# A change to a kernel

A Trainium2 kernel in raw Bass. Each change is traced through the code before it is run; then its result is given, and at the end why.

## The inputs

From the reference program:

~~~python
kernel_name = 'mk_adj_resnorm_d2_adj_r2_9e34f1'
~~~

The reference program's inputs, by name, type and shape:

~~~text
x: float32 [4096, 256]
adj: float32 [4096, 4096]
L0_gnn_Wks: float32 [8, 256, 64]
L0_gnn_Wqs: float32 [8, 256, 64]
L0_gnn_Wvs: float32 [8, 256, 64]
L0_gnn_Wo: float32 [8, 64, 256]
L1_gnn_W_neigh: float32 [256, 256]
L1_gnn_b_neigh: float32 [256]
L1_gnn_W_self: float32 [256, 256]
L1_gnn_b_self: float32 [256]
~~~

## The kernel

This version passes the check below. Parts that the changes do not touch are left out, as marked.

~~~python
from contextlib import ExitStack
import concourse.bass as bass
from concourse import mybir
P = 128
CHUNK = 1024
SUB = 512
LN_EPS = 1e-5
DEG_EPS = 1e-5
MASK_VAL = 1e16
IDENTITY_BIAS = 0.01
LOWEST = -3.0e38
ALU = mybir.AluOpType
ACT = mybir.ActivationFunctionType
AX = mybir.AxisListType
F32 = mybir.dt.float32
F16 = mybir.dt.float16
def gnn_two_layers(nc, x, adj, Wks, Wqs, Wvs, Wo, W_neigh, b_neigh, W_self, b_self, out):
    N, D = x.shape
    H, _, KD = Wks.shape
    T = N // P
    DC = D // P
    NC = N // CHUNK
# ... lines 23 to 27 left out
    Q_HEADS = (3, 4, 7)
    assert 2 * KD == P and D == 2 * P and NC == 4 and NS == 8 and H == 8
    scratch = nc.dram_tensor("x_plus_attention", [N, D], F32, kind="Internal").ap()
    with ExitStack() as ctx:
        def sb(name, shape, dt):
            return ctx.enter_context(nc.sbuf_tensor(name, shape, dt))
        def sem(name):
            return ctx.enter_context(nc.semaphore(name))
# ... lines 36 to 38 left out
        mask = sb("mask", [P, 2, N], F32)
# ... lines 40 to 42 left out
        wq = sb("wq", [P, DC, H, KD], F32)
        wreg = sb("wreg", [P, H, D], F32)
        x_tile = sb("x_tile", [P, D], F32)
        xT_tile = sb("xT_tile", [P, DC, P], F32)
        y_tile = sb("y_tile", [P, D], F32)
# ... lines 48 to 51 left out
        ident = sb("ident", [P, P], F32)
        y_stat = sb("y_stat", [P, 6], F32)
        y_mean_var = sb("y_mean_var", [P, 2], F32)
        mean_var = sb("mean_var", [P, T, 2], F32)
        chunk_max = sb("chunk_max", [P, 2, NC], F32)
        neg_max = sb("neg_max", [P, 2], F32)
        chunk_sum = sb("chunk_sum", [P, 2, NC], F32)
        row_sum = sb("row_sum", [P, 1], F32)
        inv_sum = sb("inv_sum", [P, 1], F32)
        landing, addmask = mask[:, 0, :], mask[:, 1, :]
        vflat = vstack[:, :, :, :].rearrange("p h t k -> p (h t k)")
        x_all = vflat[:, 0:2 * T * D].bitcast(F32).rearrange("p (t d) -> p t d", d=D)
        k_pair = vflat[:, 2 * T * D:2 * T * D + 4 * N].rearrange(
            "p (i s n) -> p i s n", i=2, s=2)
        xT_all = prob
        wflat = wreg[:, :, :].rearrange("p h d -> p (h d)")
        wk = wflat[:, 0:DC * H * KD].rearrange("p (c h k) -> p c h k", c=DC, h=H)
        wv = wflat[:, DC * H * KD:2 * DC * H * KD].rearrange("p (c h k) -> p c h k", c=DC, h=H)
# ... lines 70 to 76 stand in the diff
        def carve(first, *shape):
            n = 1
            for s in shape:
                n *= s
# ... lines 81 to 95 stand in the diff
        inv_deg = [carve(5956 + i, 1) for i in range(2)]
        stats1 = [carve(5960 + 8 * i, 6) for i in range(2)]
        mean_var1 = [carve(5976 + 2 * i, 2) for i in range(2)]
        std1 = [carve(5980 + i, 1) for i in range(2)]
# ... lines 100 to 105 stand in the diff
        turn_ps = [banks[:, 4 + i, :] for i in range(3)]
        av_ps = banks[:, 7, 0:2 * P]
        def bank_of(h, use):
            before = sum(q < h for q in Q_HEADS)
            late = int(h in Q_HEADS)
            place = {"project": 4, "queries": 5}.get(use)
            if place is None:
                place = use if use < 4 else use + 1 + late
            return turn_ps[((NS + 1) * h + before + place) % 3]
        assert (H * (NS + 1) + len(Q_HEADS)) % 3 == 0
        x_loaded = [sem(f"x_loaded_{i}") for i in range(4)]
        wkv_loaded, wq_loaded, wo_loaded = sem("wkv_loaded"), sem("wq_loaded"), sem("wo_loaded")
        xtile_loaded, adj_loaded, y_stored = sem("xtile_loaded"), sem("adj_loaded"), sem("y_stored")
        const_ready, const_step = sem("const_ready"), sem("const_step")
        xT_filled, xT_emptied = sem("xT_filled"), sem("xT_emptied")
        kv_filled, kv_hi, kv_lo = sem("kv_filled"), sem("kv_hi"), sem("kv_lo")
        k_spread = [sem(f"k_spread_{i}") for i in range(2)]
        q_spread = [sem(f"q_spread_{i}") for i in range(2)]
        scores_ready, masked_ready, neg_max_ready = (
            sem("scores_ready"), sem("masked_ready"), sem("neg_max_ready"))
        exp_ready, transposed = sem("exp_ready"), sem("transposed")
        hi_ready, lo_ready, av_done = sem("hi_ready"), sem("lo_ready"), sem("av_done")
        parts_ready, head_ready, projected, y_added = (
            sem("parts_ready"), sem("head_ready"), sem("projected"), sem("y_added"))
        sum_ready, inv_ready = sem("sum_ready"), sem("inv_ready")
        xT_made, xT_ready = sem("xT_made"), sem("xT_ready")
        q_made, q_hi_ready, q_lo_ready = sem("q_made"), sem("q_hi_ready"), sem("q_lo_ready")
        pool_step, mask_ready = sem("pool_step"), sem("mask_ready")
        y_loaded = [sem(f"y_loaded_{i}") for i in range(4)]
        y_last_loaded, w1_loaded = sem("y_last_loaded"), sem("w1_loaded")
        adj1_loaded = [sem(f"adj1_loaded_{i}") for i in range(2)]
        out_stored = [sem(f"out_stored_{i}") for i in range(2)]
        mv_kept = sem("mv_kept")
# ... lines 139 to 155 stand in the diff
        scratch_rows = scratch.rearrange("(t p) d -> t p d", p=P)
        out_rows = out.rearrange("(t p) d -> t p d", p=P)
        block = ctx.enter_context(nc.Block())
        def wait_apart(eng, semaphore, value):
            eng.wait_ge(semaphore, value)
            eng.nop(nofuse=True)
        @block.sync
        def _(sp):
            for i in range(4):
                sp.dma_start(x_all[:, i * T // 4:(i + 1) * T // 4, :],
                             x[i * N // 4:(i + 1) * N // 4, :].rearrange("(t p) d -> p t d", p=P)
                             ).then_inc(x_loaded[i], 16)
            for c in range(DC):
                sp.dma_start(wk[:, c], Wks[:, c * P:(c + 1) * P, :].rearrange("h p k -> p h k")
                             ).then_inc(wkv_loaded, 16)
                sp.dma_start(wv[:, c], Wvs[:, c * P:(c + 1) * P, :].rearrange("h p k -> p h k")
                             ).then_inc(wkv_loaded, 16)
                sp.dma_start(wq[:, c], Wqs[:, c * P:(c + 1) * P, :].rearrange("h p k -> p h k")
                             ).then_inc(wq_loaded, 16)
            sp.dma_start(x_tile[:, :], x_rows[0]).then_inc(xtile_loaded, 16)
            sp.dma_start(landing, adj_rows[0]).then_inc(adj_loaded, 16)
            def spread_q(t, part):
                sp.wait_ge(q_lo_ready, 2 * t + part + 1)
                even = slice(part * HH, (part + 1) * HH, 2)
                odd = slice(part * HH + 1, (part + 1) * HH, 2)
                for q in (q_hi, q_lo):
                    for half in range(2):
                        sp.dma_start(q[half * KD:(half + 1) * KD, odd, :], q[KD:P, even, :]
                                     ).then_inc(q_spread[part], 16)
                sp.wait_ge(q_spread[part], 96 * t + 64)
                for q in (q_hi, q_lo):
                    sp.dma_start(q[KD:P, even, :], q[0:KD, even, :]).then_inc(q_spread[part], 16)
            for part in range(2):
                spread_q(0, part)
            for j in range(H // 2):
                for s, ready in enumerate((kv_hi, kv_lo)):
                    sp.wait_ge(ready, (j + 1) * NS)
                    for e in range(2):
                        sp.dma_start(kstack[s * KD:(s + 1) * KD, 2 * j + e, :],
                                     k_pair[e * KD:(e + 1) * KD, j % 2, s, :]).then_inc(k_spread[j % 2], 16)
            sp.wait_ge(kv_filled, H // 2 * NS + T)
            for half in range(2):
                sp.dma_start(wreg[half * KD:(half + 1) * KD], Wo.rearrange("h k o -> k h o")
                             ).then_inc(wo_loaded, 16)
            def next_tile(t):
                sp.wait_ge(mask_ready, t * NC + NC)
                sp.dma_start(landing, adj_rows[t + 1]).then_inc(adj_loaded, 16)
            def store_tile(t):
                sp.wait_ge(y_added, t * H + H)
                sp.dma_start(scratch_rows[t], y_tile[:, :]).then_inc(y_stored, 16)
            def next_x(t):
                sp.wait_ge(y_added, t * H + 1)
                sp.dma_start(x_tile[:, :], x_rows[t + 1]).then_inc(xtile_loaded, 16)
# ... lines 209 to 214 left out
            with sp.Fori(1, T - 1) as t:
# ... lines 216 to 220 left out
            sp.wait_ge(transposed, (T * H - 1) * NS)
            for i, (w, b) in enumerate(((W_self, b_self), (W_neigh, b_neigh))):
                sp.dma_start(w_raw[i], w.rearrange("(c p) f -> p c f", p=P)).then_inc(w1_loaded, 16)
                sp.dma_start(bias_bc[i], b.rearrange("(a f) -> a f", a=1).broadcast_to([P, D])
                             ).then_inc(w1_loaded, 16)
            sp.wait_ge(scores_ready, T * H * NC)
            sp.wait_ge(y_stored, 16 * (T - 1))
            for i in range(4):
                a, b = i * T // 4, min((i + 1) * T // 4, T - 1)
                sp.dma_start(h32[:, a:b, :], scratch[a * P:b * P, :].rearrange("(t p) d -> p t d", p=P)
                             ).then_inc(y_loaded[i], 16)
            sp.wait_ge(mask_ready, T * NC)
            sp.dma_start(mask[:, 0, :], adj_rows[0]).then_inc(adj1_loaded[0], 16)
            store_tile(T - 1)
            sp.wait_ge(y_stored, 16 * T)
            sp.dma_start(h32[:, T - 1, :], scratch_rows[T - 1]).then_inc(y_last_loaded, 16)
            sp.wait_ge(masked_ready, T * H * NC)
# ... lines 238 to 244 stand in the diff
                    sp.wait_ge(out_ready, 2 * t2 + i + 1)
                    sp.dma_start(out_rows[2 * t2 + i], o_tile[i]).then_inc(out_stored[i], 16)
            next_adj(0)
            with sp.Fori(1, T // 2 - 1) as t2:
                next_adj(t2)
                store_out(t2 - 1)
            store_out(T // 2 - 2)
            store_out(T // 2 - 1)
            for i in range(2):
                sp.wait_ge(out_stored[i], 16 * (T // 2))
        @block.gpsimd
        def _(pool):
            pool.memset(ident[:, :], 0.0).then_inc(const_step, 1)
            pool.wait_ge(const_step, 1)
            pool.affine_select(out=ident[:, :], in_=ident[:, :], compare_op=ALU.not_equal, fill=1.0,
                               base=0, pattern=[[-1, P]], channel_multiplier=1).then_inc(const_ready, 1)
            pool.wait_ge(const_ready, 1)
            POOL_STEPS = NC + 5
            def prepare_mask(t, c):
                cols = slice(c * CHUNK, (c + 1) * CHUNK)
                if c == 0:
                    wait_apart(pool, adj_loaded, 16 * t + 16)
                pool.tensor_scalar(landing[:, cols], landing[:, cols], -1.0, None, ALU.add
                                   ).then_inc(pool_step, 1)
            def mask_diagonal(t):
                base = POOL_STEPS * t + NC
                here = bass.ds(t * P, P)
                pool.wait_ge(pool_step, base)
                pool.tensor_copy(diag[:, :], mask[:, 0, here]).then_inc(pool_step, 1)
                wait_apart(pool, pool_step, base + 1)
                pool.tensor_scalar(diag_pos[:, :], diag[:, :], 0.0, IDENTITY_BIAS / MASK_VAL,
                                   ALU.max, ALU.add).then_inc(pool_step, 1)
                pool.wait_ge(pool_step, base + 2)
                pool.tensor_tensor(diag_pos[:, :], diag_pos[:, :], ident[:, :], ALU.mult
# ... lines 279 to 282 left out
                pool.tensor_tensor(mask[:, 0, here], diag[:, :], diag_pos[:, :], ALU.add
                                   ).then_inc(pool_step, 1)
            def write_mask(t, c):
                if c == 0:
                    wait_apart(pool, pool_step, POOL_STEPS * (t + 1))
                cols = slice(c * CHUNK, (c + 1) * CHUNK)
                pool.tensor_scalar(addmask[:, cols], landing[:, cols], MASK_VAL, None, ALU.mult
                                   ).then_inc(mask_ready, 1)
            for c in range(NC):
# ... lines 292 to 295 left out
            with pool.Fori(0, T - 1) as t:
# ... lines 297 to 299 left out
                for c in range(NC):
                    wait_apart(pool, masked_ready, (t * H + H - 1) * NC + c + 1)
                    write_mask(t + 1, c)
        @block.tensor
        def _(pe):
            def make_xT(t):
                bank = bank_of(Q_HEADS[0], "queries")
                pe.wait_ge(xtile_loaded, 16 * t + 16)
                for c in range(DC):
                    mm = pe.transpose(bank[:, c * P:(c + 1) * P], x_tile[:, c * P:(c + 1) * P], ident[:, :])
                mm.then_inc(xT_made, 1)
            def make_q(t, part):
                bank = bank_of(Q_HEADS[1 + part], "queries")
                pe.wait_ge(xT_ready, t + 1)
                for j in range(HH // 2):
                    h = part * HH + 2 * j
                    for c in range(DC):
                        mm = pe.matmul(bank[:, j * P:(j + 1) * P],
# ... lines 318 to 320 left out
                mm.then_inc(q_made, 1)
            pe.wait_ge(const_ready, 1)
            for n in range(DC * T // BS):
# ... lines 324 to 327 left out
                for b in range(BS):
                    blk = n * BS + b
                    mm = pe.transpose(banks[:, n % 8, b * P:(b + 1) * P],
                                      x_all[:, blk % T, (blk // T) * P:(blk // T + 1) * P], ident[:, :])
                mm.then_inc(xT_filled, 1)
            pe.wait_ge(xT_emptied, DC * T // BS)
            pe.wait_ge(wq_loaded, 16 * DC)
# ... lines 335 to 338 left out
            pe.wait_ge(wkv_loaded, 16 * 2 * DC)
            n = 0
            for j in range(H // 2):
                for m in range(NS):
                    if n >= 8:
                        pe.wait_ge(kv_lo, n - 7)
                    for c in range(DC):
                        mm = pe.matmul(banks[:, n % 8, :],
# ... lines 347 to 349 left out
                    mm.then_inc(kv_filled, 1)
                    n += 1
            for t in range(T):
                pe.wait_ge(kv_lo, n - 7)
                for c in range(DC):
                    mm = pe.matmul(banks[:, n % 8, :], xT_all[:, c, t * P:(t + 1) * P],
                                   wv[:, c].rearrange("p h k -> p (h k)"),
                                   start=(c == 0), stop=(c == DC - 1))
                mm.then_inc(kv_filled, 1)
# ... lines 359 to 362 left out
            def scores(g, h, c, t):
                if c == 0 and h % HH == 0:
                    pe.wait_ge(q_spread[h // HH], 96 * (t + 1))
                if not (isinstance(g, int) and g == 0 and c < 2):
                    pe.wait_ge(masked_ready, g * NC + c - 1)
                for part, q in enumerate((q_hi, q_lo)):
                    for b in range(CHUNK // SUB):
                        mm = pe.matmul(score_ps[c % 2][:, b, :], q[:, h, :],
                                       kstack[:, h, c * CHUNK + b * SUB:c * CHUNK + (b + 1) * SUB],
                                       start=(part == 0), stop=(part == 1), skip_group_check=True)
                mm.then_inc(scores_ready, 1)
            def turn(g, h, s):
                if s % 2 == 0:
                    pe.wait_ge(exp_ready, g * NC + s // 2 + 1)
                bank = bank_of(h, s)
                for b in range(BS):
                    m = s * BS + b
                    mm = pe.transpose(bank[:, b * P:(b + 1) * P], prob[:, h % 2, m * P:(m + 1) * P],
                                      ident[:, :])
                mm.then_inc(transposed, 1)
            def values(g, h, s):
                pe.wait_ge(lo_ready, g * NS + s + 1)
                for b in range(BS):
                    m = s * BS + b
                    mm = pe.matmul(av_ps, vstack[:, h, m, :],
                                   probT[:, s % NPT, b].rearrange("p s q -> p (s q)"),
                                   start=(m == 0), stop=(m == T - 1))
                mm.then_inc(av_done, 1)
            def project(g, h):
                pe.wait_ge(head_ready, g + 1)
                mm = pe.matmul(bank_of((h + 1) % H, "project")[:, 0:D], head_out[:, :], wreg[:, h, :],
                               start=True, stop=True)
                mm.then_inc(projected, 1)
# ... lines 396 to 398 left out
            def tile(t, first=False, last=False):
                for h in range(H):
# ... lines 401 to 403 left out
                    before = not (first and h == 0)
# ... lines 405 to 419 left out
                    if before:
                        pe.wait_ge(parts_ready, g)
                    values(g, h, 0)
                    values(g, h, 1)
                    if before:
                        project(g - 1, ph)
# ... lines 426 to 428 left out
                    if late:
                        if not last:
# ... lines 431 to 436 left out
                    values(g, h, 2)
                    if late:
                        pe.wait_ge(y_added, g)
# ... lines 440 to 444 left out
                    values(g, h, 3)
                    if not late:
                        if before:
                            pe.wait_ge(y_added, g)
                    elif not last:
# ... lines 450 to 452 left out
                            pe.wait_ge(q_lo_ready, 2 * t + 2 + Q_HEADS.index(h))
                    turn(g, h, 6)
                    values(g, h, 4)
                    turn(g, h, 7)
                    nh2, nt2 = (h + 2, t) if h < H - 2 else (h + 2 - H, t + 1)
                    if not (last and h >= H - 2):
                        scores(g + 2, nh2, 0, nt2)
                    values(g, h, 5)
            tile(0, first=True)
# ... lines 462 to 471 stand in the diff
                    for o in range(2):
# ... lines 473 to 479 stand in the diff
                    if t >= 2:
                        pe.wait_ge(hT_ready, t - 1)
                    for c in range(DC):
                        mm = pe.transpose(banks[:, 2 + t % 2, c * P:(c + 1) * P],
                                          h32[:, t, c * P:(c + 1) * P], ident[:, :])
                    mm.then_inc(hT_made, 1)
# ... lines 486 to 500 stand in the diff
                for b in range(8):
                    m = 8 * k + b
                    mm = pe.transpose(bank[:, b * P:(b + 1) * P], adj16[i][:, m * P:(m + 1) * P],
                                      ident16[:, :])
                mm.then_inc(adjT_made, 1)
            def aggregate(t, i, k):
                pe.wait_ge(adjT_by_act if k % 2 == 0 else adjT_by_dve, 2 * t + k // 2 + 1)
# ... lines 508 to 555 stand in the diff
                act.wait_ge(xT_filled, n + 1)
                blk = n * BS
                act.activation(xT_all[:, blk // T, (blk % T) * P:(blk % T + BS) * P], banks[:, n % 8, :],
                               ACT.Copy).then_inc(xT_emptied, 1)
            def copy_xT(t):
                act.wait_ge(xT_made, t + 1)
                act.activation(xT_tile[:, :, :].rearrange("p c q -> p (c q)"),
                               bank_of(Q_HEADS[0], "queries")[:, 0:D], ACT.Copy).then_inc(xT_ready, 1)
            def high_q(t, part):
                act.wait_ge(q_made, 2 * t + part + 1)
                act.activation(q_hi[:, part * HH:(part + 1) * HH:2, :],
                               bank_of(Q_HEADS[1 + part], "queries")[:, 0:2 * P].rearrange(
                                   "p (j q) -> p j q", j=2), ACT.Copy, scale=SCALE).then_inc(q_hi_ready, 1)
# ... lines 569 to 572 left out
            for j in range(H // 2):
                for m in range(NS):
# ... lines 575 to 577 left out
                    act.activation(k_pair[:, j % 2, 0, m * SUB:(m + 1) * SUB], banks[:, n % 8, :], ACT.Copy
# ... lines 579 to 582 left out
            for t in range(T):
                act.wait_ge(kv_filled, n + 1)
                act.activation(vstack[:, :, t, 0:KD], banks[:, n % 8, :].rearrange("p (h k) -> p h k", h=H),
                               ACT.Copy).then_inc(kv_hi, 1)
                n += 1
            def exps(g, h, c):
                if c == 0:
                    act.wait_ge(neg_max_ready, g + 1)
                cols = prob[:, h % 2, c * CHUNK:(c + 1) * CHUNK]
                act.activation(cols, cols, ACT.Exp, bias=neg_max[:, h % 2:h % 2 + 1],
                               accum_out=chunk_sum[:, h % 2, c:c + 1]).then_inc(exp_ready, 1)
            def high(g, h, s):
                act.wait_ge(transposed, g * NS + s + 1)
                act.activation(probT[:, s % NPT, :, 0, :], bank_of(h, s).rearrange("p (b q) -> p b q", b=BS),
                               ACT.Copy).then_inc(hi_ready, 1)
            def take_parts(g):
                act.wait_ge(av_done, g * NS + NS)
                act.activation(head_parts[:, :, :].rearrange("p s q -> p (s q)"), av_ps, ACT.Copy
                               ).then_inc(parts_ready, 1)
            exps(0, 0, 0)
            def tile(t, first=False, last=False):
                for h in range(H):
# ... lines 605 to 608 left out
                    if not (first and h == 0):
                        take_parts(g - 1)
# ... lines 611 to 614 left out
                    if h in Q_HEADS and not last:
                        if h == Q_HEADS[0]:
                            copy_xT(t + 1)
                        else:
                            high_q(t + 1, Q_HEADS.index(h) - 1)
                    high(g, h, 4)
                    high(g, h, 5)
                    high(g, h, 6)
                    if not (last and h == H - 1):
                        exps(g + 1, h + 1, 0)
                    high(g, h, 7)
            tile(0, first=True)
# ... lines 627 to 653 stand in the diff
                act.wait_ge(adjT_made, 4 * t + k + 1)
                if not (isinstance(t, int) and t < 2):
                    act.wait_ge(agg_done, t - 1)
                act.activation(adjT[i][:, 8 * k * P:8 * (k + 1) * P], banks[:, k, :].bitcast(F16), ACT.Copy
                               ).then_inc(adjT_by_act, 1)
            def scale_low(t, i):
                act.wait_ge(agg_done, t + 1)
# ... lines 661 to 677 stand in the diff
                    more = not (last and i == 1)
                    before = not (first and i == 0)
                    if before:
# ... lines 681 to 688 stand in the diff
                        convert(t + 2, i, t2 + 1)
                    if before:
                        deviation(t - 1, 1 - i)
            pair(0, first=True)
            with act.Fori(1, T // 2 - 1) as t2:
# ... lines 694 to 700 stand in the diff
            def low_q(t, part):
                dve.wait_ge(q_hi_ready, 2 * t + part + 1)
                even = slice(part * HH, (part + 1) * HH, 2)
                dve.scalar_tensor_tensor(out=q_lo[:, even, :],
                                         in0=bank_of(Q_HEADS[1 + part], "queries")[:, 0:2 * P].rearrange(
                                             "p (j q) -> p j q", j=2), scalar=SCALE, in1=q_hi[:, even, :],
                                         op0=ALU.mult, op1=ALU.subtract).then_inc(q_lo_ready, 1)
            low_q(0, 0)
            low_q(0, 1)
            n = 0
            for j in range(H // 2):
                for m in range(NS):
                    dve.wait_ge(kv_hi, n + 1)
                    cols = slice(m * SUB, (m + 1) * SUB)
                    dve.tensor_tensor(k_pair[:, j % 2, 1, cols], banks[:, n % 8, :], k_pair[:, j % 2, 0, cols],
                                      ALU.subtract).then_inc(kv_lo, 1)
                    n += 1
            for t in range(T):
                dve.wait_ge(kv_hi, n + 1)
                dve.tensor_tensor(vstack[:, :, t, KD:P], banks[:, n % 8, :].rearrange("p (h k) -> p h k", h=H),
                                  vstack[:, :, t, 0:KD], ALU.subtract).then_inc(kv_lo, 1)
                n += 1
            def y_stats(t):
                dve.wait_ge(y_added, t * H + H)
                dve.bn_stats(y_stat[:, :], y_tile[:, :]).then_inc(stats_ready, 1)
            def y_aggr(t):
                wait_apart(dve, stats_ready, t + 1)
                dve.bn_aggr(y_mean_var[:, :], y_stat[:, :]).then_inc(mv_ready, 1)
            def y_keep(t):
                wait_apart(dve, mv_ready, t + 1)
                dve.tensor_copy(mean_var[:, bass.ds(t, 1), :].rearrange("p t s -> p (t s)"), y_mean_var[:, :]
                                ).then_inc(mv_kept, 1)
            def add_mask(g, h, c, t):
                if h == 0:
                    wait_apart(dve, mask_ready, t * NC + c + 1)
                wait_apart(dve, scores_ready, g * NC + c + 1)
                cols = slice(c * CHUNK, (c + 1) * CHUNK)
                dve.tensor_tensor_reduce(prob[:, h % 2, cols],
                                         score_ps[c % 2].rearrange("p b n -> p (b n)"), addmask[:, cols],
                                         1.0, LOWEST, ALU.add, ALU.max,
                                         chunk_max[:, h % 2, c:c + 1]).then_inc(masked_ready, 1)
            def max_of_row(g, h):
                dve.wait_ge(masked_ready, g * NC + NC)
                dve.tensor_reduce(neg_max[:, h % 2:h % 2 + 1], chunk_max[:, h % 2, :], AX.X, ALU.max,
                                  negate=True).then_inc(neg_max_ready, 1)
            def low(g, h, s):
                dve.wait_ge(hi_ready, g * NS + s + 1)
                dve.tensor_tensor(probT[:, s % NPT, :, 1, :], bank_of(h, s).rearrange("p (b q) -> p b q", b=BS),
                                  probT[:, s % NPT, :, 0, :], ALU.subtract).then_inc(lo_ready, 1)
            def add_parts(g):
                dve.wait_ge(parts_ready, g + 1)
                dve.tensor_tensor(head_out[:, :], head_parts[:, 0, :], head_parts[:, 1, :], ALU.add
                                  ).then_inc(head_ready, 1)
            def sum_row(g, h):
                dve.wait_ge(exp_ready, g * NC + NC)
                dve.tensor_reduce(row_sum[:, :], chunk_sum[:, h % 2, :], AX.X, ALU.add).then_inc(sum_ready, 1)
            def invert_sum(g):
                dve.wait_ge(sum_ready, g + 1)
                dve.reciprocal(inv_sum[:, :], row_sum[:, :]).then_inc(inv_ready, 1)
            def add_head(g, h, t):
                dve.wait_ge(projected, g + 1)
                dve.wait_ge(inv_ready, g + 1)
                if h > 0:
                    dve.wait_ge(y_added, g)
                else:
                    dve.wait_ge(xtile_loaded, 16 * t + 16)
                    if not (isinstance(t, int) and t == 0):
                        dve.wait_ge(y_stored, 16 * t)
                dve.scalar_tensor_tensor(out=y_tile[:, :], in0=bank_of((h + 1) % H, "project")[:, 0:D],
                                         scalar=inv_sum[:, 0:1],
                                         in1=x_tile[:, :] if h == 0 else y_tile[:, :],
                                         op0=ALU.mult, op1=ALU.add).then_inc(y_added, 1)
            for c in range(NC):
                add_mask(0, 0, c, 0)
            max_of_row(0, 0)
            def tile(t, first=False, last=False):
                for h in range(H):
                    g = t * H + h
                    ahead = not (last and h == H - 1)
# ... lines 780 to 784 left out
                    if not (first and h == 0):
                        add_parts(g - 1)
# ... lines 787 to 790 left out
                    if h in Q_HEADS:
                        add_head(g - 1, (h - 1) % H, t)
                    if ahead:
                        add_mask(g + 1, nh, 2, nt)
                    if h not in Q_HEADS and not (first and h == 0):
                        add_head(g - 1, (h - 1) % H, t)
                    sum_row(g, h)
                    if h in Q_HEADS[1:] and not last:
                        low_q(t + 1, Q_HEADS.index(h) - 1)
                    if not first and h == 0:
                        y_stats(t - 1)
                    low(g, h, 4)
                    if not first and h == 0:
                        y_aggr(t - 1)
                    invert_sum(g)
                    if ahead:
                        add_mask(g + 1, nh, 3, nt)
                        max_of_row(g + 1, nh)
                    low(g, h, 5)
                    if not first and h == 0:
                        y_keep(t - 1)
                    low(g, h, 6)
                    low(g, h, 7)
            tile(0, first=True)
# ... lines 815 to 854 stand in the diff
            def empty_adj(t, i, k):
                dve.wait_ge(adjT_made, 4 * t + k + 1)
                if not (isinstance(t, int) and t < 2):
                    dve.wait_ge(agg_done, t - 1)
                dve.tensor_copy(adjT[i][:, 8 * k * P:8 * (k + 1) * P], banks[:, k, :].bitcast(F16)
# ... lines 860 to 870 stand in the diff
                dve.wait_ge(z_step, 4 * t + 2)
                dve.bn_stats(stats1[i], z[i]).then_inc(z_step, 1)
                wait_apart(dve, z_step, 4 * t + 3)
                dve.bn_aggr(mean_var1[i], stats1[i]).then_inc(z_step, 1)
# ... lines 875 to 881 stand in the diff
                                  ALU.subtract, ALU.mult).then_inc(out_ready, 1)
            degree(0, 0)
            empty_adj(0, 0, 1)
            empty_adj(0, 0, 3)
            def pair(t2, first=False, last=False):
                for i in range(2):
                    t = 2 * t2 + i
                    more = not (last and i == 1)
                    if not (first and i == 0):
                        neighbours(t - 1, 1 - i)
                    if more:
# ... lines 893 to 895 left out
                    if not (first and i == 0):
                        add_and_relu(t - 1, 1 - i)
                        normalise(t - 1, 1 - i, t2 - 1 + i)
            pair(0, first=True)
            with dve.Fori(1, T // 2 - 1) as t2:
                pair(t2)
            pair(T // 2 - 1, last=True)
# ... lines 903 to 926 left out
~~~

## The check

Each version is built for the chip and then run in the instruction-level simulator with its race detector on. The run must end, and the outputs must be finite and agree with the reference within bounds. A version can fail by a data race, a semaphore race, a deadlock, NaN or inf, wrong values, a read of memory that it has not written, or a refusal by the build. The simulator fills memory that was never written with NaN and refuses most reads of bytes that still belong to an earlier tile.

## Change 1, to the kernel above

~~~diff
--- before.py
+++ after.py
@@ -70,7 +70,7 @@
         kflat = kstack[:, :, :].rearrange("p h n -> p (h n)")
         h32 = kflat[:, 0:2 * T * D].bitcast(F32).rearrange("p (t d) -> p t d", d=D)
         self_term = kflat[:, 2 * T * D:4 * T * D].bitcast(F32).rearrange("p (t d) -> p t d", d=D)
-        hsplit = vflat[:, 0:2 * T * D].rearrange("p (t s d) -> p t s d", t=T, s=2)
+        gsplit = vflat[:, 0:2 * T * D].rearrange("p (t s d) -> p t s d", t=T, s=2)
         adj16 = [vflat[:, 2 * T * D + i * N:2 * T * D + (i + 1) * N] for i in range(2)]
         adjT = [vflat[:, 2 * T * D + (2 + i) * N:2 * T * D + (3 + i) * N] for i in range(2)]
         pflat = prob[:, :, :].rearrange("p a n -> p (a n)")
@@ -81,15 +81,14 @@
             v = pflat[:, first:first + n]
             return v if len(shape) == 1 else v.rearrange("p (a b) -> p a b", a=shape[0])
         w_raw = [carve(0, 2, D), carve(512, 2, D)]
-        wT = [carve(1024, DC, D), carve(1536, DC, D)]
+        wT = carve(1024, DC, 2 * D)
         bias_bc = [carve(2048, D), carve(2304, D)]
         bias_sum = carve(2560, D)
         hT = [carve(2816 + i * D, DC, P) for i in range(2)]
         std_all = carve(3328, T)
         inv_std_all = carve(3360, T)
         agg_lo = [carve(3392 + i * D, D) for i in range(2)]
-        h_neigh = [carve(3904 + i * D, D) for i in range(2)]
-        hnT = [carve(4416 + i * D, DC, P) for i in range(2)]
+        neigh = [carve(3904 + i * D, D) for i in range(2)]
         z = [carve(4928 + i * D, D) for i in range(2)]
         o_tile = [carve(5440 + i * D, D) for i in range(2)]
         deg = [carve(5952 + i, 1) for i in range(2)]
@@ -100,6 +99,7 @@
         inv_std1 = [carve(5984 + i, 1) for i in range(2)]
         eps_col = carve(5988, 1)
         deg_raw = [carve(5990 + i, 1) for i in range(2)]
+        deg_part = [carve(5992 + NC * i, NC) for i in range(2)]
         ident16 = carve(6016, P // 2).bitcast(F16)
         banks = ctx.enter_context(nc.psum_tensor("banks", [P, 8, 512], F32))
         score_ps = [banks[:, 2 * i:2 * i + 2, :] for i in range(2)]
@@ -139,17 +139,15 @@
         stats_ready, mv_ready, std_ready, inv_std_ready, normed = (
             sem("stats_ready"), sem("mv_ready"), sem("std_ready"), sem("inv_std_ready"), sem("normed"))
         eps_ready, bias_ready, ident16_ready = sem("eps_ready"), sem("bias_ready"), sem("ident16_ready")
-        h_hi_ready, h_lo_ready = sem("h_hi_ready"), sem("h_lo_ready")
+        g_hi_ready, g_lo_ready = sem("g_hi_ready"), sem("g_lo_ready")
         wT_made, wT_ready = sem("wT_made"), sem("wT_ready")
-        hT_made, hT_ready, self_made, self_ready = (
-            sem("hT_made"), sem("hT_ready"), sem("self_made"), sem("self_ready"))
+        hT_made, hT_ready, linear_made, self_ready = (
+            sem("hT_made"), sem("hT_ready"), sem("linear_made"), sem("self_ready"))
         adj16_ready, adjT_made, adjT_by_act, adjT_by_dve = (
             sem("adj16_ready"), sem("adjT_made"), sem("adjT_by_act"), sem("adjT_by_dve"))
-        agg_done, agg_lo_ready, deg_ready, inv_deg_ready, h_neigh_ready = (
-            sem("agg_done"), sem("agg_lo_ready"), sem("deg_ready"), sem("inv_deg_ready"),
-            sem("h_neigh_ready"))
-        hnT_made, hnT_ready, lin_done, z_step = (
-            sem("hnT_made"), sem("hnT_ready"), sem("lin_done"), sem("z_step"))
+        agg_done, agg_lo_ready, deg_part_ready, deg_raw_ready, inv_deg_ready, neigh_ready, z_step = (
+            sem("agg_done"), sem("agg_lo_ready"), sem("deg_part_ready"), sem("deg_raw_ready"),
+            sem("inv_deg_ready"), sem("neigh_ready"), sem("z_step"))
         std1_ready, out_ready = sem("std1_ready"), sem("out_ready")
         adj_rows = adj.rearrange("(t p) m -> t p m", p=P)
         x_rows = x.rearrange("(t p) d -> t p d", p=P)
@@ -238,7 +236,10 @@
             sp.dma_start(mask[:, 1, :], adj_rows[1]).then_inc(adj1_loaded[1], 16)
             def next_adj(t2):
                 for i in range(2):
-                    sp.wait_ge(adj16_ready, 2 * t2 + i + 1)
+                    if isinstance(t2, int) and t2 == 0:
+                        sp.wait_ge(deg_part_ready, NC * (i + 1))
+                    else:
+                        sp.wait_ge(adj16_ready, 2 * t2 + i - 1)
                     sp.dma_start(mask[:, i, :], adj_rows[2 * t2 + i + 2]).then_inc(adj1_loaded[i], 16)
             def store_out(t2):
                 for i in range(2):
@@ -462,10 +463,7 @@
             with pe.Fori(1, T - 1) as t:
                 tile(t)
             tile(T - 1, last=True)
-            values(T * H - 1, H - 1, 6)
-            values(T * H - 1, H - 1, 7)
-            project(T * H - 1, H - 1)
-            pe.wait_ge(y_added, T * H)
+            pe.wait_ge(masked_ready, T * H * NC)
             pe.wait_ge(w1_loaded, 64)
             for i in range(2):
                 for c in range(DC):
@@ -473,7 +471,11 @@
                         mm = pe.transpose(banks[:, i, c * D + o * P:c * D + (o + 1) * P],
                                           w_raw[i][:, o, c * P:(c + 1) * P], ident[:, :])
                 mm.then_inc(wT_made, 1)
+            values(T * H - 1, H - 1, 6)
+            values(T * H - 1, H - 1, 7)
+            project(T * H - 1, H - 1)
             pe.wait_ge(wT_ready, 2)
+            pe.wait_ge(y_added, T * H)
             for t in range(T + 1):
                 if t < T:
                     pe.wait_ge(normed, t + 1)
@@ -486,15 +488,18 @@
                 if t >= 1:
                     u = t - 1
                     pe.wait_ge(hT_ready, u + 1)
-                    if u >= 2:
-                        pe.wait_ge(self_ready, u - 1)
+                    if u >= 4:
+                        pe.wait_ge(g_lo_ready, u - 3)
                     for c in range(DC):
-                        mm = pe.matmul(banks[:, 4 + u % 2, 0:D], hT[u % 2][:, c, :], wT[0][:, c, :],
+                        mm = pe.matmul(banks[:, 4 + u % 4, :], hT[u % 2][:, c, :], wT[:, c, :],
                                        start=(c == 0), stop=(c == DC - 1))
-                    mm.then_inc(self_made, 1)
+                    mm.then_inc(linear_made, 1)
             def turn_adj(t, i, k):
                 if k == 0:
-                    pe.wait_ge(adj16_ready, t + 1)
+                    if isinstance(t, int) and t < 2:
+                        pe.wait_ge(deg_part_ready, NC * (t + 1))
+                    else:
+                        pe.wait_ge(adj16_ready, t - 1)
                 if not (isinstance(t, int) and t == 0):
                     pe.wait_ge(adjT_by_act if k % 2 == 0 else adjT_by_dve, 2 * t + k // 2 - 1)
                 bank = banks[:, k, :].bitcast(F16)
@@ -508,48 +513,28 @@
                 for b in range(8):
                     m = 8 * k + b
                     mm = pe.matmul(banks[:, 4 + i, :], adjT[i][:, m * P:(m + 1) * P],
-                                   hsplit[:, m].rearrange("p s d -> p (s d)"),
+                                   gsplit[:, m].rearrange("p s d -> p (s d)"),
                                    start=(m == 0), stop=(m == T - 1))
                 if k == 3:
                     mm.then_inc(agg_done, 1)
-            def turn_neigh(t, i):
-                pe.wait_ge(h_neigh_ready, t + 1)
-                for c in range(DC):
-                    mm = pe.transpose(banks[:, 6, c * P:(c + 1) * P], h_neigh[i][:, c * P:(c + 1) * P],
-                                      ident[:, :])
-                mm.then_inc(hnT_made, 1)
-            def linear(t, i):
-                pe.wait_ge(hnT_ready, t + 1)
-                for c in range(DC):
-                    mm = pe.matmul(banks[:, 7, 0:D], hnT[i][:, c, :], wT[1][:, c, :],
-                                   start=(c == 0), stop=(c == DC - 1))
-                mm.then_inc(lin_done, 1)
-            pe.wait_ge(self_ready, T)
-            pe.wait_ge(h_lo_ready, T)
+            pe.wait_ge(hT_ready, T)
             pe.wait_ge(ident16_ready, 1)
             for k in range(4):
                 turn_adj(0, 0, k)
+            pe.wait_ge(g_lo_ready, T)
             def pair(t2, first=False, last=False):
                 for i in range(2):
                     t = 2 * t2 + i
-                    more = not (last and i == 1)
-                    before = not (first and i == 0)
                     for k in range(4):
-                        if more:
+                        if not (last and i == 1):
                             turn_adj(t + 1, 1 - i, k)
-                        if k == 0 and t2 != 0 if isinstance(t2, int) else k == 0:
-                            pe.wait_ge(h_neigh_ready, t - 1)
+                        if k == 0 and not first:
+                            pe.wait_ge(neigh_ready, t - 1)
                         aggregate(t, i, k)
-                        if k == 0 and before:
-                            turn_neigh(t - 1, 1 - i)
-                        if k == 2 and before:
-                            linear(t - 1, 1 - i)
             pair(0, first=True)
             with pe.Fori(1, T // 2 - 1) as t2:
                 pair(t2)
             pair(T // 2 - 1, last=True)
-            turn_neigh(T - 1, 1)
-            linear(T - 1, 1)
         @block.scalar
         def _(act):
             for n in range(DC * T // BS):
@@ -627,27 +612,43 @@
             with act.Fori(1, T - 1) as t:
                 tile(t)
             tile(T - 1, last=True)
-            take_parts(T * H - 1)
             for i in range(2):
                 act.wait_ge(wT_made, i + 1)
-                act.activation(wT[i].rearrange("p c o -> p (c o)"), banks[:, i, :], ACT.Copy
+                act.activation(wT[:, :, i * D:(i + 1) * D],
+                               banks[:, i, :].rearrange("p (c o) -> p c o", c=DC), ACT.Copy
                                ).then_inc(wT_ready, 1)
+            take_parts(T * H - 1)
+            def deviations(first, last, kept):
+                act.wait_ge(mv_kept, kept)
+                act.activation(std_all[:, first:last], mean_var[:, first:last, 1], ACT.Sqrt, bias=eps_col
+                               ).then_inc(std_ready, 1)
+            def convert_chunk(i, c):
+                if c == 0:
+                    act.wait_ge(adj1_loaded[i], 16)
+                cols = slice(c * CHUNK, (c + 1) * CHUNK)
+                act.activation(adj16[i][:, cols], mask[:, i, cols], ACT.Copy,
+                               accum_out=deg_part[i][:, c:c + 1]).then_inc(deg_part_ready, 1)
             act.wait_ge(eps_ready, 1)
-            act.wait_ge(mv_kept, T)
-            act.activation(std_all, mean_var[:, :, 1], ACT.Sqrt, bias=eps_col).then_inc(std_ready, 1)
-            for t in range(T):
-                act.wait_ge(normed, t + 1)
-                act.activation(hsplit[:, t, 0, :], h32[:, t, :], ACT.Copy).then_inc(h_hi_ready, 1)
-                act.wait_ge(hT_made, t + 1)
-                if t >= 2:
-                    act.wait_ge(self_made, t - 1)
-                act.activation(hT[t % 2].rearrange("p c q -> p (c q)"), banks[:, 2 + t % 2, 0:D], ACT.Copy
-                               ).then_inc(hT_ready, 1)
+            deviations(0, T - 1, T - 1)
+            for t in range(T + 1):
+                if t < T:
+                    act.wait_ge(hT_made, t + 1)
+                    if t >= 2:
+                        act.wait_ge(linear_made, t - 1)
+                    act.activation(hT[t % 2].rearrange("p c q -> p (c q)"), banks[:, 2 + t % 2, 0:D],
+                                   ACT.Copy).then_inc(hT_ready, 1)
+                if t == T // 2:
+                    deviations(T - 1, T, T)
+                if t >= 1:
+                    act.wait_ge(linear_made, t)
+                    act.activation(gsplit[:, t - 1, 0, :], banks[:, 4 + (t - 1) % 4, D:2 * D], ACT.Copy
+                                   ).then_inc(g_hi_ready, 1)
+                if t % 3 == 0 and 0 < t <= 6 * NC:
+                    convert_chunk((t // 3 - 1) // NC, (t // 3 - 1) % NC)
             def convert(t, i, t2):
                 act.wait_ge(adj1_loaded[i], 16 * t2 + 16)
-                if not (isinstance(t, int) and t < 2):
-                    act.wait_ge(adjT_made, 4 * t - 4)
-                    act.wait_ge(inv_deg_ready, 2 * t - 2)
+                act.wait_ge(adjT_made, 4 * t - 4)
+                act.wait_ge(inv_deg_ready, 2 * t - 2)
                 act.activation(adj16[i], mask[:, i, :], ACT.Copy, accum_out=deg_raw[i]
                                ).then_inc(adj16_ready, 1)
             def empty_adj(t, i, k):
@@ -661,17 +662,11 @@
                 act.wait_ge(inv_deg_ready, 2 * t + 2)
                 act.activation(agg_lo[i], banks[:, 4 + i, D:2 * D], ACT.Copy, scale=inv_deg[i]
                                ).then_inc(agg_lo_ready, 1)
-            def copy_neigh(t, i):
-                act.wait_ge(hnT_made, t + 1)
-                act.activation(hnT[i].rearrange("p c q -> p (c q)"), banks[:, 6, 0:D], ACT.Copy
-                               ).then_inc(hnT_ready, 1)
             def deviation(t, i):
                 act.wait_ge(z_step, 4 * t + 4)
                 act.activation(std1[i], mean_var1[i][:, 1:2], ACT.Sqrt, bias=eps_col).then_inc(std1_ready, 1)
-            convert(0, 0, 0)
             empty_adj(0, 0, 0)
             empty_adj(0, 0, 2)
-            convert(1, 1, 0)
             def pair(t2, first=False, last=False):
                 for i in range(2):
                     t = 2 * t2 + i
@@ -681,8 +676,6 @@
                         scale_low(t - 1, 1 - i)
                     if more:
                         empty_adj(t + 1, 1 - i, 0)
-                    if before:
-                        copy_neigh(t - 1, 1 - i)
                     if more:
                         empty_adj(t + 1, 1 - i, 2)
                     if not last:
@@ -694,7 +687,6 @@
                 pair(t2)
             pair(T // 2 - 1, last=True)
             scale_low(T - 1, 1)
-            copy_neigh(T - 1, 1)
             deviation(T - 1, 1)
         @block.vector
         def _(dve):
@@ -815,40 +807,50 @@
             with dve.Fori(1, T - 1) as t:
                 tile(t)
             tile(T - 1, last=True)
-            add_parts(T * H - 1)
-            add_head(T * H - 1, H - 1, T - 1)
-            y_stats(T - 1)
-            y_aggr(T - 1)
-            y_keep(T - 1)
             dve.memset(eps_col, LN_EPS).then_inc(eps_ready, 1)
             dve.tensor_copy(ident16, ident[:, :]).then_inc(ident16_ready, 1)
             dve.wait_ge(w1_loaded, 64)
             dve.tensor_tensor(bias_sum, bias_bc[0], bias_bc[1], ALU.add).then_inc(bias_ready, 1)
-            dve.wait_ge(std_ready, 1)
-            dve.reciprocal(inv_std_all, std_all).then_inc(inv_std_ready, 1)
-            dve.wait_ge(inv_std_ready, 1)
+            add_parts(T * H - 1)
+            add_head(T * H - 1, H - 1, T - 1)
+            def invert_deviations(first, last, count):
+                dve.wait_ge(std_ready, count)
+                dve.reciprocal(inv_std_all[:, first:last], std_all[:, first:last]).then_inc(inv_std_ready, 1)
+                dve.wait_ge(inv_std_ready, count)
+            def normalise_y(t):
+                if t == T - 1:
+                    dve.wait_ge(y_last_loaded, 16)
+                elif t % (T // 4) == 0:
+                    dve.wait_ge(y_loaded[t // (T // 4)], 16)
+                dve.tensor_scalar(h32[:, t, :], h32[:, t, :], mean_var[:, t, 0:1],
+                                  inv_std_all[:, t:t + 1], ALU.subtract, ALU.mult).then_inc(normed, 1)
+            def take_linear(u):
+                dve.wait_ge(g_hi_ready, u + 1)
+                dve.tensor_tensor(self_term[:, u, :], banks[:, 4 + u % 4, 0:D], bias_sum, ALU.add
+                                  ).then_inc(self_ready, 1)
+                dve.tensor_tensor(gsplit[:, u, 1, :], banks[:, 4 + u % 4, D:2 * D], gsplit[:, u, 0, :],
+                                  ALU.subtract).then_inc(g_lo_ready, 1)
+            y_stats(T - 1)
+            y_aggr(T - 1)
             dve.wait_ge(bias_ready, 1)
-            AHEAD = 2
+            invert_deviations(0, T - 1, 1)
+            y_keep(T - 1)
+            AHEAD = 3
             for t in range(T + AHEAD):
+                if t == T - 1:
+                    invert_deviations(T - 1, T, 2)
                 if t < T:
-                    if t == T - 1:
-                        dve.wait_ge(y_last_loaded, 16)
-                    elif t % (T // 4) == 0:
-                        dve.wait_ge(y_loaded[t // (T // 4)], 16)
-                    dve.tensor_scalar(h32[:, t, :], h32[:, t, :], mean_var[:, t, 0:1],
-                                      inv_std_all[:, t:t + 1], ALU.subtract, ALU.mult).then_inc(normed, 1)
+                    normalise_y(t)
                 if t >= AHEAD:
-                    u = t - AHEAD
-                    dve.wait_ge(h_hi_ready, u + 1)
-                    dve.tensor_tensor(hsplit[:, u, 1, :], h32[:, u, :], hsplit[:, u, 0, :], ALU.subtract
-                                      ).then_inc(h_lo_ready, 1)
-                    dve.wait_ge(self_made, u + 1)
-                    dve.tensor_tensor(self_term[:, u, :], banks[:, 4 + u % 2, 0:D], bias_sum, ALU.add
-                                      ).then_inc(self_ready, 1)
+                    take_linear(t - AHEAD)
+            for i in range(2):
+                dve.wait_ge(deg_part_ready, NC * (i + 1))
+                dve.tensor_reduce(deg_raw[i], deg_part[i], AX.X, ALU.add).then_inc(deg_raw_ready, 1)
+                dve.wait_ge(deg_raw_ready, i + 1)
             def degree(t, i):
-                dve.wait_ge(adj16_ready, t + 1)
                 if not (isinstance(t, int) and t < 2):
-                    dve.wait_ge(h_neigh_ready, t - 1)
+                    dve.wait_ge(adj16_ready, t - 1)
+                    dve.wait_ge(neigh_ready, t - 1)
                 dve.tensor_scalar(deg[i], deg_raw[i], DEG_EPS, None, ALU.add).then_inc(inv_deg_ready, 1)
                 dve.wait_ge(inv_deg_ready, 2 * t + 1)
                 dve.reciprocal(inv_deg[i], deg[i]).then_inc(inv_deg_ready, 1)
@@ -860,11 +862,11 @@
                                 ).then_inc(adjT_by_dve, 1)
             def neighbours(t, i):
                 dve.wait_ge(agg_lo_ready, t + 1)
-                dve.scalar_tensor_tensor(out=h_neigh[i], in0=banks[:, 4 + i, 0:D], scalar=inv_deg[i],
-                                         in1=agg_lo[i], op0=ALU.mult, op1=ALU.add).then_inc(h_neigh_ready, 1)
+                dve.scalar_tensor_tensor(out=neigh[i], in0=banks[:, 4 + i, 0:D], scalar=inv_deg[i],
+                                         in1=agg_lo[i], op0=ALU.mult, op1=ALU.add).then_inc(neigh_ready, 1)
             def add_and_relu(t, i):
-                dve.wait_ge(lin_done, t + 1)
-                dve.tensor_tensor(z[i], banks[:, 7, 0:D], self_term[:, t, :], ALU.add).then_inc(z_step, 1)
+                dve.wait_ge(neigh_ready, t + 1)
+                dve.tensor_tensor(z[i], neigh[i], self_term[:, t, :], ALU.add).then_inc(z_step, 1)
                 dve.wait_ge(z_step, 4 * t + 1)
                 dve.scalar_tensor_tensor(out=z[i], in0=z[i], scalar=0.0, in1=h32[:, t, :],
                                          op0=ALU.max, op1=ALU.add).then_inc(z_step, 1)
@@ -875,7 +877,7 @@
             def normalise(t, i, stored):
                 dve.wait_ge(std1_ready, t + 1)
                 dve.reciprocal(inv_std1[i], std1[i]).then_inc(inv_std_ready, 1)
-                dve.wait_ge(inv_std_ready, t + 2)
+                dve.wait_ge(inv_std_ready, t + 3)
                 if not (isinstance(stored, int) and stored <= 0):
                     dve.wait_ge(out_stored[i], 16 * stored)
                 dve.tensor_scalar(o_tile[i], z[i], mean_var1[i][:, 0:1], inv_std1[i],
~~~

### Trace

1. Hunks in order.
- hsplit becomes gsplit over vflat columns 0 to 16383. wT becomes one `carve(1024, DC, 2 * D)`, h_neigh becomes neigh, hnT goes, and deg_part is at 5992.
- Semaphores are renamed: g_hi/g_lo, linear_made, deg_part_ready, deg_raw_ready, neigh_ready.
- SP: next_adj waits are altered.
- PE: weight transposes (banks 0, 1) move before the final values/project. The linear writes a whole bank 4+u%4. turn_adj waits change; turn_neigh and linear go.
- ACT: wT copies move before the last take_parts. deviations are split in two, g_hi copies are added, and chunked conversion of adjacency tiles 0 and 1 enters the loop.
- DVE: constants move earlier, take_linear is new, two deg_part reduces are added, add_and_relu reads neigh, and the inv_std_ready count is t+3.

2. Carves, with T=32, D=256, NC=4. wT takes 2*512 = 1024 columns, 1024 to 2047, ending where bias_bc begins. deg_part[0] is 5992..5995 and deg_part[1] is 5996..5999. They clear deg_raw (5990, 5991) and ident16 (6016). neigh takes 3904..4415, below z at 4928. No overlap among them.

3. Do the early `dve.memset(eps_col...)` and ident16 copy hit prob[:,1] while head 255 is still read? Columns 5988 and 6016 are in half 1, in blocks m=14 and 15, turned at s=3. DVE has passed low(255,7,7), which waits hi_ready 2048, and ACT had waited transposed 2048. All turns and exps are over, so the writes are ordered. w_raw and wT are in half 0, last turned for g=254; SP waits `transposed, (T * H - 1) * NS`, which covers that.

4. Moved weight transposes. Banks 0 and 1 are score_ps[0]; `pe.wait_ge(masked_ready, T * H * NC)` ends DVE's last read. w1_loaded needs nothing from the final values or project, as SP issues it before store_tile(T-1). ACT waits wT_made before take_parts, and PE produces it before values 6, so no cycle arises. DVE's w1_loaded wait precedes add_parts and is likewise free. Project for g=255 uses turn_ps[4%3=1], bank 5, last used by turn s=6 (65+8=73, 73%3=1). values(...,6) waits that lo_ready first.

5. Layout of wT: `banks[:, i, :]` as (c o) goes to `wT[:, :, i*D:(i+1)*D]`, both [P,2,256]. i=0 is W_self and i=1 W_neigh. The matmul moves 512 fp32 columns into one 2 KiB bank, exactly the PSUM limit in the Trainium skill. Columns 0:D feed self_term and D:2D feed gsplit, matching the halves.

6. Are banks 4 to 7 free at u=0..3? `pe.wait_ge(y_added, T * H)` follows add_head, which followed parts_ready, so ACT's bank 7 read and DVE's bank 5 read are done. Lo_ready covers the other turns. At u=4, g_lo_ready 1 means take_linear(0) finished; it had waited g_hi_ready 1, so ACT's read is over too. The self_term add stands before it on the same DVE queue, which the Trainium skill's PSUM page calls strict FIFO; updates fire on completion. At u=31 the wait is 28, take_linear(27), which shares bank 7. No two engines meet in one bank.

7. Does the loop stall? DVE's take_linear(u) is at trip u+3, after normed reaches u+4. It needs ACT trip u+1, which needs hT_made u+2 (normed u+2) and linear_made u+1. PE needs hT_ready u+1 and g_lo_ready u-3, both earlier. With u=0: normed is 4 and ACT needs two transposes. With u=31: trip 34, normed 32, ACT trip 32. ACT writes hT[t%2] after linear_made t-1, so its old reader is done.

8. Split deviations. The first waits mv_kept 31, given by y_keep(30) inside tile 31. DVE calls y_keep(31) after inverting with std_ready 1; ACT reads only tiles 0..30, so columns are disjoint. At ACT trip 16 mv_kept 32 has been given before DVE's loop. DVE waits std_ready 2 at t=31. ACT trip 16 needs only early normed values. inv_std_ready is then 2, so normalise(0) waits 3 = t+3.

9. convert_chunk at t=3,6,..,24 gives indices 0..7: tile 0 chunks 0..3, then tile 1. adj16 overlays vstack; ACT has seen linear_made, issued after all values, so those reads are over. adj1_loaded[1] needs masked_ready full and y_stored 512, which come from completed attention and the final y store. No dependence returns to ACT's loop. deg_part_ready ends at 8. DVE waits 4 then 8, reduces, then waits deg_raw_ready before degree reads.

10. Re-based adj16_ready: the first increment is convert(2), so convert(t) gives t-1. turn_adj(2) waits 1 and turn_adj(31) waits 30, the total. SP next_adj(0) waits deg_part_ready 4 and 8. next_adj(1) waits 1 and 2, after tiles 2 and 3 were converted; next_adj(14) waits 27 and 28. adj1_loaded[i] goes to 32 only after its first tile is converted, so no two DMAs fill one count. convert(2) waits adjT_made 4 and inv_deg_ready 2; at t=31 they are 120 and 60. Hence the deg_raw overwrite follows degree(t-2). Any DVE degree calls in the omitted pair lines are not visible.

11. Second-layer start. PE waits hT_ready T before banks 2, 3 and has waited wT_ready 2 for banks 0, 1. It then waits `g_lo_ready, T` before aggregate reads gsplit or writes banks 4, 5. ACT's high halves are included through g_hi_ready. First aggregates 0 and 1 need no neigh_ready; aggregate 2 waits 1 and aggregate 31 waits 30, each the tile two back in that bank.

12. Is self_term still ordered for add_and_relu, now that PE no longer waits self_ready? The write at u=31 precedes the g_lo operation at u=31 in DVE's FIFO. PE waits that, then agg_done, agg_lo_ready and DVE's wait follow. The waits carry completion round to the reader. `dve.wait_ge(neigh_ready, t + 1)` also orders neigh before z.

13. Algebra: A(hW)/deg equals (Ah/deg)W, and bias_sum enters once through self_term. agg_lo[i] is rewritten only after agg_done t+1, behind neigh_ready t-1. inv_deg[i] is rewritten after the same neigh_ready. gsplit high plus low retains precision, as the high and low split of h did before.

14. No fault followed from the printed lines. The riskiest access is the full-bank linear output reusing banks 4 to 7 beside ACT and DVE reads; `pe.wait_ge(g_lo_ready, u - 3)` closes it, with y_added T*H for the first use. Residual doubt lies in the omitted lines and the implicit FIFO order of self_term. The forecast is a pass.

Verdict before the run: it passes the check (chance of passing: 88 in 100).

### Result

The version passed the check.

## Why change 1 passed

A near version failed with a data race:

~~~text
PsumBankConflict: PSUM bank conflict (core 0): Activation READ(banks) and the earlier DVE READ(banks) both use PSUM bank 4, partitions 0-31, and nothing orders them: the earlier instruction is DVE instruction #5609 and engine Activation is only synchronized with DVE instructions through #5606.
Prior Instruction I-6906 : DVE TensorTensor wait:S[linear_made]>=1 out=[dt.float32@kstack_set+8192:[[16384, 128], [1, 256]]] in=[dt.float32@banks_set+2048:[[4096, 128], [1, 256]], dt.float32@prob_set+2560:[[8192, 128], [1, 256]]] op=AluOpType.add  update:S[self_ready]++1
[cut]
~~~

From that version to this one:

~~~diff
--- before.py
+++ after.py
@@ -826,8 +826,7 @@
                                   inv_std_all[:, t:t + 1], ALU.subtract, ALU.mult).then_inc(normed, 1)
             def take_linear(u):
-                dve.wait_ge(linear_made, u + 1)
+                dve.wait_ge(g_hi_ready, u + 1)
                 dve.tensor_tensor(self_term[:, u, :], banks[:, 4 + u % 4, 0:D], bias_sum, ALU.add
                                   ).then_inc(self_ready, 1)
-                dve.wait_ge(g_hi_ready, u + 1)
                 dve.tensor_tensor(gsplit[:, u, 1, :], banks[:, 4 + u % 4, D:2 * D], gsplit[:, u, 0, :],
                                   ALU.subtract).then_inc(g_lo_ready, 1)
~~~

After each linear matmul, ACT and DVE both read the whole-bank output in `banks[:, 4 + u % 4, ...]`. ACT takes columns `D:2 * D` into the high half of `gsplit`; DVE takes `0:D` for `self_term`, then `D:2 * D` for the low half. ACT starts on `linear_made`. DVE's first read is kept behind it by `dve.wait_ge(g_hi_ready, u + 1)`, an increment attached to ACT's read.

In the near version that first read waited only on `linear_made`, and `g_hi_ready` came after it. At u=0 both engines could therefore read bank 4 at once. The message names this: DVE TensorTensor with `wait:S[linear_made]>=1`, in `banks_set+2048` (2048 / 512 = bank 4), updating `self_ready`, against an Activation read of bank 4. Disjoint columns do not help.

The deciding rule is in the message and on the PSUM skill page: two engines may not use one bank and quadrant at once, even both reading. The page reports `PSUM_COLLISION` and wrong data on trn2.

PE's reuse is held by `pe.wait_ge(g_lo_ready, u - 3)`: that increment ends DVE's reads, and DVE had waited for ACT's.

The trace in hindsight. The forecast was right. Step 6 decided it: it took `g_hi_ready` 1 as proof that ACT's read is over and concluded that no two engines meet in one bank. It argued this mainly for PE's reuse, and step 14 names `g_lo_ready` as the closing line; the near run shows that the place of `g_hi_ready`, before the first DVE read, matters as much. The pass settles, for the simulator, step 12's doubt about `self_term` without a wait on `self_ready`; it does not settle the chip. Step 10 left the `degree` calls open because the deciding pair lines are left out.

To carry over. When a change makes one PSUM bank hold results for two reading engines, check that the first read of one engine waits for the completion of the other engine's last read of that result, even where their columns are disjoint.
